# Projection phase: the per-head RMS factor of q and k moves from ScalarE Sqrt plus VectorE reciprocal to one GpSimd power

A Trainium2 kernel in raw Bass, reviewed for correctness before it was run.

## The reference

~~~python
import numpy as np
import jax
import jax.numpy as jnp
def _softmax(x, axis=-1):
    return jax.nn.softmax(x, axis=axis)
def _gelu(x):
    return jax.nn.gelu(x, approximate=True)
def _silu(x):
    return jax.nn.silu(x)
def _sigmoid(x):
    return jax.nn.sigmoid(x)
def _layernorm(x, axis=-1, eps=1e-05):
    m = jnp.mean(x, axis=axis, keepdims=True)
    v = jnp.var(x, axis=axis, keepdims=True)
    return (x - m) / jnp.sqrt(v + eps)
def _scatter_add(tgt, idx, src, axis=0):
    return tgt.at[idx].add(src)
def _segment_sum(src, seg, n):
    return jax.ops.segment_sum(src, seg, n)
kernel_name = 'mk_recurrent_d2_jaxref_r8_56ee85'
def setup_inputs(seed: int=0):
    np.random.seed(seed)
    _w = jnp.asarray
    def _L0_attn_setup():
        import jax, jax.numpy as jnp
        import numpy as np
        import math
        N_HEAD = 8
        N_EMBD = 128
        HEAD_DIM = N_EMBD // N_HEAD // 2
        LAYER_IDX = 4
        LAMBDA_INIT = 0.8 - 0.6 * math.exp(-0.3 * LAYER_IDX)
        RMS_EPS = float(jnp.finfo(jnp.float32).eps)
        LN_EPS = 1e-05
        def rmsnorm(x):
            return x * jax.lax.rsqrt(jnp.mean(x * x, axis=-1, keepdims=True) + RMS_EPS)
        def layernorm(x):
            mu = jnp.mean(x, axis=-1, keepdims=True)
            var = jnp.mean(jnp.square(x - mu), axis=-1, keepdims=True)
            return (x - mu) * jax.lax.rsqrt(var + LN_EPS)
        def rope_tables(T, dim, dtype):
            inv_freq = 1.0 / 10000.0 ** (np.arange(0, dim, 2, dtype=np.float32) / dim)
            t = np.arange(T, dtype=np.float32)
            freqs = np.outer(t, inv_freq)
            return (jnp.asarray(np.cos(freqs), dtype), jnp.asarray(np.sin(freqs), dtype))
        def apply_rotary(x, cos, sin):
            d = x.shape[-1] // 2
            x1, x2 = (x[..., :d], x[..., d:])
            c = cos[None, :, None, :]
            s = sin[None, :, None, :]
            return jnp.concatenate([x1 * c + x2 * s, -x1 * s + x2 * c], axis=-1)
        key = jax.random.key(seed)
        ks = jax.random.split(key, 9)
        B, T, C = (4, 256, N_EMBD)
        scale = 1.0 / math.sqrt(C)
        return {'x': jax.random.normal(ks[0], (B, T, C), jnp.float32), 'Wq': jax.random.normal(ks[1], (C, C), jnp.float32) * scale, 'Wk': jax.random.normal(ks[2], (C, C), jnp.float32) * scale, 'Wv': jax.random.normal(ks[3], (C, C), jnp.float32) * scale, 'Wproj': jax.random.normal(ks[4], (C, C), jnp.float32) * scale, 'lq1': jax.random.normal(ks[5], (HEAD_DIM,), jnp.float32) * 0.1, 'lk1': jax.random.normal(ks[6], (HEAD_DIM,), jnp.float32) * 0.1, 'lq2': jax.random.normal(ks[7], (HEAD_DIM,), jnp.float32) * 0.1, 'lk2': jax.random.normal(ks[8], (HEAD_DIM,), jnp.float32) * 0.1}
    _L0_attn_in = _L0_attn_setup()
    def _L0_ffn_setup():
        import jax, jax.numpy as jnp
        import numpy as np
        BLOCK = 16
        _GRID = jnp.array([0.0, 0.5, 1.0, 1.5, 2.0, 3.0, 4.0, 6.0], dtype=jnp.float32)
        _MID = jnp.array([0.25, 0.75, 1.25, 1.75, 2.5, 3.5, 5.0], dtype=jnp.float32)
        def fp4_quant_dequant(x):
            shape = x.shape
            xb = x.reshape(shape[:-1] + (shape[-1] // BLOCK, BLOCK))
            scale = jnp.max(jnp.abs(xb), axis=-1, keepdims=True) / 6.0
            scale = jnp.maximum(scale, jnp.float32(1e-12))
            xn = xb / scale
            idx = jnp.searchsorted(_MID, jnp.abs(xn))
            q = _GRID[idx] * jnp.sign(xn) * scale
            return q.reshape(shape)
        def fp4_linear(x, w):
            xq = fp4_quant_dequant(x)
            wq = fp4_quant_dequant(w)
            return jnp.einsum('bsk,nk->bsn', xq, wq)
        key = jax.random.key(seed)
        k1, k2, k3, k4 = jax.random.split(key, 4)
        H, I = (128, 352)
        x = jax.random.normal(k1, (4, 512, H), dtype=jnp.float32)
        w_gate = jax.random.normal(k2, (I, H), dtype=jnp.float32) * 0.02
        w_up = jax.random.normal(k3, (I, H), dtype=jnp.float32) * 0.02
        w_down = jax.random.normal(k4, (H, I), dtype=jnp.float32) * 0.02
        return {'x': x, 'w_gate': w_gate, 'w_up': w_up, 'w_down': w_down}
    _L0_ffn_in = _L0_ffn_setup()
    def _L1_attn_setup():
        import jax, jax.numpy as jnp
        import numpy as np
        NUM_HEADS = 16
        EPS = 1e-12
        def _l2norm(t):
            n = jnp.linalg.norm(t, axis=-1, keepdims=True)
            return t / jnp.maximum(n, EPS)
        key = jax.random.key(seed)
        ks = jax.random.split(key, 5)
        N, C, d = (16, 128, 128)
        x = jax.random.normal(ks[0], (N, C, d), dtype=jnp.float32)
        Wq = jax.random.normal(ks[1], (d, d), dtype=jnp.float32) * 0.02
        Wk = jax.random.normal(ks[2], (d, d), dtype=jnp.float32) * 0.02
        Wv = jax.random.normal(ks[3], (d, d), dtype=jnp.float32) * 0.02
        Wo = jax.random.normal(ks[4], (d, d), dtype=jnp.float32) * 0.02
        norm_const = 0.5 * jnp.ones((1, NUM_HEADS, 1, 1), dtype=jnp.float32)
        return {'x': x, 'Wq': Wq, 'Wk': Wk, 'Wv': Wv, 'Wo': Wo, 'norm_const': norm_const}
    _L1_attn_in = _L1_attn_setup()
    def _L1_ffn_setup():
        import jax, jax.numpy as jnp
        import numpy as np
        TOP_K = 2
        key = jax.random.key(seed)
        k0, k1, k2, k3, k4 = jax.random.split(key, 5)
        B, S, H, I, E = (1, 512, 128, 256, 8)
        hidden_states = jax.random.normal(k0, (B, S, H), dtype=jnp.float32)
        wg = jax.random.normal(k1, (E, H), dtype=jnp.float32) * 0.02
        w1 = jax.random.normal(k2, (E, I, H), dtype=jnp.float32) * 0.02
        w3 = jax.random.normal(k3, (E, I, H), dtype=jnp.float32) * 0.02
        w2 = jax.random.normal(k4, (E, H, I), dtype=jnp.float32) * 0.02
        return {'hidden_states': hidden_states, 'wg': wg, 'w1': w1, 'w3': w3, 'w2': w2}
    _L1_ffn_in = _L1_ffn_setup()
    _d = {'L0_attn_x': _L0_attn_in['x'], 'L0_attn_Wq': _L0_attn_in['Wq'], 'L0_attn_Wk': _L0_attn_in['Wk'], 'L0_attn_Wv': _L0_attn_in['Wv'], 'L0_attn_Wproj': _L0_attn_in['Wproj'], 'L0_attn_lq1': _L0_attn_in['lq1'], 'L0_attn_lk1': _L0_attn_in['lk1'], 'L0_attn_lq2': _L0_attn_in['lq2'], 'L0_attn_lk2': _L0_attn_in['lk2'], 'L0_ffn_w_gate': _L0_ffn_in['w_gate'], 'L0_ffn_w_up': _L0_ffn_in['w_up'], 'L0_ffn_w_down': _L0_ffn_in['w_down'], 'L1_attn_Wq': _L1_attn_in['Wq'], 'L1_attn_Wk': _L1_attn_in['Wk'], 'L1_attn_Wv': _L1_attn_in['Wv'], 'L1_attn_Wo': _L1_attn_in['Wo'], 'L1_attn_norm_const': _L1_attn_in['norm_const'], 'L1_ffn_wg': _L1_ffn_in['wg'], 'L1_ffn_w1': _L1_ffn_in['w1'], 'L1_ffn_w3': _L1_ffn_in['w3'], 'L1_ffn_w2': _L1_ffn_in['w2']}
    _x0 = _d['L0_attn_x']
    _d['L0_attn_x'] = jax.random.normal(jax.random.fold_in(jax.random.key(seed), 1), (4, 1024, 128), dtype=_x0.dtype)
    del _x0
    return _d
def reference(L0_attn_x, L0_attn_Wq, L0_attn_Wk, L0_attn_Wv, L0_attn_Wproj, L0_attn_lq1, L0_attn_lk1, L0_attn_lq2, L0_attn_lk2, L0_ffn_w_gate, L0_ffn_w_up, L0_ffn_w_down, L1_attn_Wq, L1_attn_Wk, L1_attn_Wv, L1_attn_Wo, L1_attn_norm_const, L1_ffn_wg, L1_ffn_w1, L1_ffn_w3, L1_ffn_w2):
    def _L0_attn_ref(x, Wq, Wk, Wv, Wproj, lq1, lk1, lq2, lk2):
        import jax, jax.numpy as jnp
        import numpy as np
        import math
        N_HEAD = 8
        N_EMBD = 128
        HEAD_DIM = N_EMBD // N_HEAD // 2
        LAYER_IDX = 4
        LAMBDA_INIT = 0.8 - 0.6 * math.exp(-0.3 * LAYER_IDX)
        RMS_EPS = float(jnp.finfo(jnp.float32).eps)
        LN_EPS = 1e-05
        def rmsnorm(x):
            return x * jax.lax.rsqrt(jnp.mean(x * x, axis=-1, keepdims=True) + RMS_EPS)
        def layernorm(x):
            mu = jnp.mean(x, axis=-1, keepdims=True)
            var = jnp.mean(jnp.square(x - mu), axis=-1, keepdims=True)
            return (x - mu) * jax.lax.rsqrt(var + LN_EPS)
        def rope_tables(T, dim, dtype):
            inv_freq = 1.0 / 10000.0 ** (np.arange(0, dim, 2, dtype=np.float32) / dim)
            t = np.arange(T, dtype=np.float32)
            freqs = np.outer(t, inv_freq)
            return (jnp.asarray(np.cos(freqs), dtype), jnp.asarray(np.sin(freqs), dtype))
        def apply_rotary(x, cos, sin):
            d = x.shape[-1] // 2
            x1, x2 = (x[..., :d], x[..., d:])
            c = cos[None, :, None, :]
            s = sin[None, :, None, :]
            return jnp.concatenate([x1 * c + x2 * s, -x1 * s + x2 * c], axis=-1)
        B, T, C = x.shape
        H, hd = (N_HEAD, HEAD_DIM)
        q = (x @ Wq.T).reshape(B, T, 2 * H, hd)
        k = (x @ Wk.T).reshape(B, T, 2 * H, hd)
        v = (x @ Wv.T).reshape(B, T, H, 2 * hd)
        cos, sin = rope_tables(T, hd, x.dtype)
        q = apply_rotary(rmsnorm(q), cos, sin)
        k = apply_rotary(rmsnorm(k), cos, sin)
        q = jnp.transpose(q, (0, 2, 1, 3)) * (1.0 / math.sqrt(hd))
        k = jnp.transpose(k, (0, 2, 1, 3))
        v = jnp.transpose(v, (0, 2, 1, 3))
        scores = jnp.einsum('bhqd,bhkd->bhqk', q, k)
        causal = jnp.tril(jnp.ones((T, T), bool))
        scores = jnp.where(causal[None, None], scores, -jnp.inf)
        attn = jax.nn.softmax(scores.astype(jnp.float32), axis=-1).astype(scores.dtype)
        attn = attn.reshape(B, H, 2, T, T)
        lam1 = jnp.exp(jnp.sum(lq1 * lk1))
        lam2 = jnp.exp(jnp.sum(lq2 * lk2))
        lam = lam1 - lam2 + LAMBDA_INIT
        attn = attn[:, :, 0] - lam * attn[:, :, 1]
        out = jnp.einsum('bhqk,bhkd->bhqd', attn, v)
        out = layernorm(out) * (1.0 - LAMBDA_INIT)
        out = jnp.transpose(out, (0, 2, 1, 3)).reshape(B, T, C)
        return out @ Wproj.T
    def _L0_ffn_ref(x, w_gate, w_up, w_down):
        import jax, jax.numpy as jnp
        import numpy as np
        BLOCK = 16
        _GRID = jnp.array([0.0, 0.5, 1.0, 1.5, 2.0, 3.0, 4.0, 6.0], dtype=jnp.float32)
        _MID = jnp.array([0.25, 0.75, 1.25, 1.75, 2.5, 3.5, 5.0], dtype=jnp.float32)
        def fp4_quant_dequant(x):
            shape = x.shape
            xb = x.reshape(shape[:-1] + (shape[-1] // BLOCK, BLOCK))
            scale = jnp.max(jnp.abs(xb), axis=-1, keepdims=True) / 6.0
            scale = jnp.maximum(scale, jnp.float32(1e-12))
            xn = xb / scale
            idx = jnp.searchsorted(_MID, jnp.abs(xn))
            q = _GRID[idx] * jnp.sign(xn) * scale
            return q.reshape(shape)
        def fp4_linear(x, w):
            xq = fp4_quant_dequant(x)
            wq = fp4_quant_dequant(w)
            return jnp.einsum('bsk,nk->bsn', xq, wq)
        gate = fp4_linear(x, w_gate)
        y = fp4_linear(x, w_up)
        h = jax.nn.silu(gate) * y
        return fp4_linear(h, w_down)
    def _L1_attn_ref(x, Wq, Wk, Wv, Wo, norm_const):
        import jax, jax.numpy as jnp
        import numpy as np
        NUM_HEADS = 16
        EPS = 1e-12
        def _l2norm(t):
            n = jnp.linalg.norm(t, axis=-1, keepdims=True)
            return t / jnp.maximum(n, EPS)
        N, C, d = x.shape
        H = NUM_HEADS
        hd = d // H
        def proj(W):
            return (x @ W.T).reshape(N, C, H, hd).transpose(0, 2, 1, 3)
        q = _l2norm(proj(Wq))
        k = _l2norm(proj(Wk))
        v = proj(Wv)
        v = v / jnp.power(jnp.float32(C), jax.nn.sigmoid(norm_const))
        kv = jnp.einsum('nhcd,nhce->nhde', k, v)
        attn = jnp.einsum('nhcd,nhde->nhce', q, kv)
        out = attn.transpose(0, 2, 1, 3).reshape(N, C, d)
        return out @ Wo.T
    def _L1_ffn_ref(hidden_states, wg, w1, w3, w2):
        import jax, jax.numpy as jnp
        import numpy as np
        TOP_K = 2
        orig_shape = hidden_states.shape
        H = orig_shape[-1]
        E = wg.shape[0]
        x = hidden_states.reshape(-1, H)
        router_logits = x @ wg.T
        probs = jax.nn.softmax(router_logits, axis=-1)
        topk_w, topk_idx = jax.lax.top_k(probs, TOP_K)
        topk_w = topk_w / jnp.sum(topk_w, axis=-1, keepdims=True)
        expert_w = jnp.sum(jax.nn.one_hot(topk_idx, E, dtype=x.dtype) * topk_w[..., None], axis=1)
        h1 = jnp.einsum('th,eih->tei', x, w1)
        h3 = jnp.einsum('th,eih->tei', x, w3)
        y = jnp.einsum('tei,ehi->teh', jax.nn.silu(h1) * h3, w2)
        out = jnp.einsum('te,teh->th', expert_w, y)
        return out.reshape(orig_shape)
    x = L0_attn_x
    xn = _layernorm(x, axis=-1)
    s = _L0_attn_ref(xn, L0_attn_Wq, L0_attn_Wk, L0_attn_Wv, L0_attn_Wproj, L0_attn_lq1, L0_attn_lk1, L0_attn_lq2, L0_attn_lk2)
    g = _silu(_L0_ffn_ref(xn, L0_ffn_w_gate, L0_ffn_w_up, L0_ffn_w_down))
    x = x + s * g
    xn = _layernorm(x, axis=-1)
    s = _L1_attn_ref(xn, L1_attn_Wq, L1_attn_Wk, L1_attn_Wv, L1_attn_Wo, L1_attn_norm_const)
    g = _silu(_L1_ffn_ref(xn, L1_ffn_wg, L1_ffn_w1, L1_ffn_w3, L1_ffn_w2))
    x = x + s * g
    return x
_drawn_inputs = setup_inputs
def setup_inputs(seed=0):
    import zlib
    import numpy as np
    out = dict(_drawn_inputs(seed))
    spreads = {'L1_attn_norm_const': (0.5, 0.6)}
    factors = {'L0_attn_Wq': 8.0,
     'L0_attn_Wk': 8.0,
     'L0_attn_Wv': 8.0,
     'L0_attn_Wproj': 8.0,
     'L0_attn_lq1': 8.0,
     'L0_attn_lk1': 8.0,
     'L0_attn_lq2': 8.0,
     'L0_attn_lk2': 8.0,
     'L0_ffn_w_gate': 8.0,
     'L0_ffn_w_up': 8.0,
     'L0_ffn_w_down': 8.0,
     'L1_attn_Wq': 8.0,
     'L1_attn_Wk': 8.0,
     'L1_attn_Wv': 8.0,
     'L1_attn_Wo': 8.0,
     'L1_ffn_wg': 8.0,
     'L1_ffn_w1': 8.0,
     'L1_ffn_w3': 8.0,
     'L1_ffn_w2': 8.0}
    for name, (base, spread) in spreads.items():
        noise = np.random.default_rng([zlib.crc32(name.encode()), seed]).standard_normal(out[name].shape)
        drawn = base * np.exp(spread * noise) if base else spread * noise
        out[name] = jnp.asarray(drawn.astype(out[name].dtype))
    for name, factor in factors.items():
        out[name] = (out[name] * factor).astype(out[name].dtype)
    return out
~~~

## The kernel before

This version passed the check below.

Parts that the change does not touch are left out, as marked.

~~~python
import math
from contextlib import ExitStack, contextmanager
import numpy as np
import concourse.bass as bass
from concourse import mybir
F32 = mybir.dt.float32
F16 = mybir.dt.float16
U32 = mybir.dt.uint32
ALU = mybir.AluOpType
ACT = mybir.ActivationFunctionType
AX = mybir.AxisListType
ds = bass.ds
P = 128
BATCH, T, C = 4, 1024, 128
TILES = BATCH * T // P
GT = 4
GROUPS = TILES // GT
GN = GT * P
HEADS0 = 8
SUB = 2 * HEADS0
HD = 8
QUADS = 4
RB = P // QUADS
KB = T // P
QC = 512
NQC = T // QC
INNER = 352
BLK = 16
ICH = [(0, 128), (128, 128), (256, 96)]
HEADS1 = 16
EXPERTS, EI = 8, 256
SETS, SET = 2, BATCH // 2
SLOTS = (SET * 2 * T + EXPERTS * (P - 1)) // P
ROW = C + 1
BODY = 6
TRIO = BODY // 2
BODIES = SETS * SLOTS // BODY
SPARE = BODY * P
ROUND_MAGIC = 1.5 * 2.0 ** 23
LAMBDA_INIT = 0.8 - 0.6 * math.exp(-0.3 * 4)
RMS_EPS = float(np.finfo(np.float32).eps)
LN_EPS = 1e-5
FP4_MAGIC = 2.0 ** 22
FP4_SHRINK = 1.0 - 2.0 ** -22
MAGNITUDE_BITS = 0x7FFFFFFF
# ... lines 46 to 56 left out
def phase(nc, label):
    sems = []
    with ExitStack() as ctx:
        def sb(name, cols, dt=F32):
            return ctx.enter_context(nc.sbuf_tensor(f"{label}_{name}", [P, cols], dt))[:, :]
        def bank(name, banks=1, dt=F32):
            return ctx.enter_context(nc.psum_tensor(f"{label}_{name}", [P, banks * (512 if dt == F32 else 1024)], dt))[:, :]
        def sem(name):
            sems.append(nc.alloc_semaphore(name=f"{label}_{name}"))
# ... lines 66 to 69 left out
def setup_phase(nc, io, m):
    with phase(nc, "setup") as (sb, bank, sem), ExitStack() as ctx:
# ... lines 72 to 108 left out
        def _(act):
# ... lines 110 to 119 left out
            act.wait_ge(small_in, 16 * 6)
            nc.scalar.activation(nexp, ncst, ACT.Exp, scale=-1.0).then_inc(act_small, 1)
            act.wait_ge(norm_step, 2)
            nc.scalar.activation(ndiv, nsig, ACT.Exp, scale=-math.log(T)).then_inc(act_small, 1)
            act.wait_ge(x_in, 16 * BATCH)
        @block.gpsimd
        def _(pool):
            nc.gpsimd.memset(m.ident, 0.0).then_inc(const_made, 1)
            nc.gpsimd.memset(m.block_mask, 1.0).then_inc(const_made, 1)
            pool.wait_ge(const_made, 2)
            nc.gpsimd.affine_select(out=m.ident, in_=m.ident, compare_op=ALU.not_equal, fill=1.0, base=0,
                                    pattern=[[-1, P]], channel_multiplier=1).then_inc(ident_made, 1)
            heads = m.block_mask.rearrange("p (h d) -> p h d", d=HD)
            nc.gpsimd.affine_select(out=heads, in_=heads, compare_op=ALU.is_ge, fill=0.0, base=0,
                                    pattern=[[-HD, HEADS1], [0, HD]], channel_multiplier=1).then_inc(const_made, 1)
            pool.wait_ge(const_made, 3)
            nc.gpsimd.affine_select(out=heads, in_=heads, compare_op=ALU.is_ge, fill=0.0, base=HD - 1,
                                    pattern=[[HD, HEADS1], [0, HD]], channel_multiplier=-1).then_inc(const_made, 1)
        @block.vector
        def _(dve):
            nc.vector.memset(fp4_nat, 0.0).then_inc(zeroed, 1)
            nc.vector.memset(m.eps_ln, LN_EPS)
            nc.vector.memset(m.eps_rms, RMS_EPS)
            nc.vector.memset(m.eps_head, LN_EPS / (1.0 - LAMBDA_INIT) ** 2)
            nc.vector.memset(m.lam, 1.0).then_inc(lam_step, 1)
# ... lines 145 to 159 left out
            dve.wait_ge(norm_step, 1)
            nc.vector.reciprocal(nsig, nexp).then_inc(norm_step, 1)
            dve.wait_ge(w_in, 16 * 15)
            src = fp4_nat.rearrange("p (b k) -> p b k", k=BLK)
# ... lines 164 to 167 left out
            then(nc.vector.tensor_scalar(fscale, amax, 1.0 / 6.0, 1e-12, ALU.mult, ALU.max), 3)
            then(nc.vector.reciprocal(fratio, fscale), 4)
            ratios = fq.rearrange("p (b k) -> p b k", k=BLK)
            then(nc.vector.scalar_tensor_tensor(out=ratios, in0=src, scalar=FP4_SHRINK, in1=bcast(fratio, 2, BLK),
# ... lines 172 to 201 left out
                for src, rows, cols in job:
                    last = nc.tensor.transpose(turn[j % 4][0:cols, at:at + rows], src, m.ident[0:rows, 0:rows])
                    at += rows
                last.then_inc(turned, 1)
def project_phase(nc, io, m):
    with phase(nc, "project") as (sb, bank, sem), ExitStack() as ctx:
        HQK = 2 * SUB
        stats, moments = sb("stats", GT * 6), sb("moments", GT * 2)
        sdev, rstd, pad = sb("sdev", GT), sb("rstd", GT), sb("pad", 1)
        xn = [sb(f"xn{i}", GN) for i in range(2)]
        xn_t = [sb(f"xn_t{i}", GN) for i in range(2)]
        sq = sb("qk_square", GT * HQK * HD)
        ssum, sroot, rrms = sb("qk_sum", GT * HQK), sb("qk_root", GT * HQK), sb("qk_rrms", GT * HQK)
        qkn = sb("qk_normed", GT * HQK * HD)
        qcos, qsin = sb("qk_cos", GT * HQK * HD), sb("qk_sin", GT * HQK * HD)
        rot = [sb(f"rotated_{n}", GT * SUB * HD) for n in "qk"]
        parts = [[sb(f"parts_{n}{i}", GT * SUB * RB, F16) for n in "qk"] for i in range(2)]
        ps_xt = bank("ps_xt")
        ps_qkv = bank("ps_qkv", 4)
        ps_turn = [bank(f"ps_turn{i}", 1, F16) for i in range(2)]
        normed, x_turned, xt_kept = sem("normed"), sem("x_turned"), sem("xt_kept")
        xn_saved = [sem(f"xn_saved{i}") for i in range(2)]
        stat_made, mom_made, sdev_made, rstd_made = (sem(n) for n in ("stat_made", "mom_made", "sdev_made", "rstd_made"))
        qkv_made, squared, v_kept = sem("qkv_made"), sem("squared"), sem("v_kept")
        summed, rooted, rrms_made, qk_normed = (sem(n) for n in ("summed", "rooted", "rrms_made", "qk_normed"))
        cos_made, sin_made = sem("cos_made"), sem("sin_made")
        rotated, q_high, k_high, q_low, k_low = (sem(n) for n in ("rotated", "q_high", "k_high", "q_low", "k_low"))
        qk_turned = [sem(f"qk_turned{i}") for i in range(QUADS)]
        qk_kept = [sem(f"qk_kept{i}") for i in range(QUADS)]
        qkv4 = ps_qkv.rearrange("p (t c) -> p t c", c=512)
        qk_psum = qkv4[:, :, 0:2 * C].rearrange("p t (h d) -> p t h d", d=HD)
        part = [[x.rearrange("p (h s d) -> p h s d", s=4, d=HD) for x in pair] for pair in parts]
        rot_h = [x.rearrange("p (h d) -> p h d", d=HD) for x in rot]
        def rope(half, at):
            r = m.rope[:, half * GT * HD:(half + 1) * GT * HD].rearrange("p (t k) -> p t k", k=HD)
            return bcast(r[:, :, at:at + HD // 2], 2, 2 * HQK)
        def halves(x):
            return x.rearrange("p (t n d) -> p t n d", t=GT, d=HD // 2)
        def run(eng, body):
            def turn(u, odd, inner=False):
                body(*[(u + d, (odd + d) % 2) if inner or 0 <= u + d < GROUPS else None for d in (2, 1, 0, -1)])
            for u in range(-2, 1):
                turn(u, u % 2)
            with eng.Fori(0, GROUPS // 2 - 2) as it:
                turn(2 * it + 1, 1, True)
                turn(2 * it + 2, 0, True)
            for u in range(GROUPS - 3, GROUPS + 1):
                turn(u, u % 2)
        block = ctx.enter_context(nc.Block())
        @block.vector
        def _(dve):
            def body(a, b, c, d):
                if c:
                    g, odd = c
                    dve.wait_ge(qk_normed, g + 1)
                    nc.vector.tensor_tensor(halves(qcos), halves(qkn), rope(odd, 0), ALU.mult).then_inc(cos_made, 1)
                if a:
                    g, odd = a
                    once(dve, normed, g)
                    for j in range(GT):
                        ins = nc.vector.bn_stats(stats[:, 6 * j:6 * j + 6], m.x[:, ds(g * GN + j * P, P)])
                    ins.then_inc(stat_made, 1)
                    dve.wait_ge(stat_made, g + 1)
                    nc.vector.memset(pad, 0.0)
                    for j in range(GT):
                        ins = nc.vector.bn_aggr(moments[:, 2 * j:2 * j + 2], stats[:, 6 * j:6 * j + 6])
                    ins.then_inc(mom_made, 1)
                if c:
                    g, odd = c
                    dve.wait_ge(cos_made, g + 1)
                    dve.wait_ge(sin_made, g + 1)
                    once(dve, k_low, g)
                    cs = qcos.rearrange("p (t w h s d) -> p t w h s d", t=GT, w=2, s=2, d=HD // 2)
                    sn = qsin.rearrange("p (t w h s d) -> p t w h s d", t=GT, w=2, s=2, d=HD // 2)
                    for w in range(2):
                        r = rot[w].rearrange("p (t h s d) -> p t h s d", t=GT, s=2, d=HD // 2)
                        nc.vector.tensor_tensor(r[:, :, :, 0], cs[:, :, w, :, 0], sn[:, :, w, :, 1], ALU.add)
                        ins = nc.vector.tensor_tensor(r[:, :, :, 1], cs[:, :, w, :, 1], sn[:, :, w, :, 0], ALU.subtract)
                    ins.then_inc(rotated, 1)
                if b:
                    g, odd = b
                    dve.wait_ge(squared, g + 1)
                    nc.vector.tensor_reduce(ssum, sq.rearrange("p (n d) -> p n d", d=HD), AX.X, ALU.add).then_inc(summed, 1)
                if c:
                    g, odd = c
                    dve.wait_ge(q_high, g + 1)
                    nc.vector.tensor_tensor(part[odd][0][:, :, 2:4], bcast(rot_h[0], 2, 2), part[odd][0][:, :, 0:2],
                                            ALU.subtract).then_inc(q_low, 1)
                if b:
                    g, odd = b
                    dve.wait_ge(rooted, g + 1)
                    nc.vector.reciprocal(rrms, sroot).then_inc(rrms_made, 1)
                    dve.wait_ge(rrms_made, g + 1)
                    dve.wait_ge(v_kept, g + 1)
                    nc.vector.tensor_tensor(qkn.rearrange("p (t h d) -> p t h d", t=GT, d=HD), qk_psum,
                                            bcast(rrms.rearrange("p (t h) -> p t h", t=GT), 3, HD),
                                            ALU.mult).then_inc(qk_normed, 1)
                if a:
                    g, odd = a
                    dve.wait_ge(sdev_made, g + 1)
                    nc.vector.reciprocal(rstd, sdev).then_inc(rstd_made, 1)
                    dve.wait_ge(rstd_made, g + 1)
                    once(dve, xn_saved[odd], (g - odd) * 8)
                    once(dve, x_turned, g - 1)
                    for j in range(GT):
                        ins = nc.vector.tensor_scalar(xn[odd][:, j * P:(j + 1) * P], m.x[:, ds(g * GN + j * P, P)],
                                                      moments[:, 2 * j:2 * j + 1], rstd[:, j:j + 1], ALU.subtract, ALU.mult)
                    ins.then_inc(normed, 1)
            run(dve, body)
        @block.sync
        def _(sp):
            with sp.Fori(0, GROUPS // 2) as it:
                for half in range(2):
                    sp.wait_ge(normed, 2 * it + half + 1)
                    sp.dma_start(m.xn[:, ds((2 * it + half) * GN, GN)], xn[half]).then_inc(xn_saved[half], 16)
            for half in range(2):
                sp.wait_ge(xn_saved[half], 16 * GROUPS // 2)
        @block.gpsimd
        def _(pool):
            def body(a, b, c, d):
                if c:
                    g, odd = c
                    pool.wait_ge(qk_normed, g + 1)
                    nc.gpsimd.tensor_tensor(halves(qsin), halves(qkn), rope(odd, HD // 2), ALU.mult).then_inc(sin_made, 1)
                    pool.wait_ge(k_high, g + 1)
                    nc.gpsimd.tensor_tensor(part[odd][1][:, :, 1::2], bcast(rot_h[1], 2, 2), part[odd][1][:, :, 0::2],
                                            ALU.subtract).then_inc(k_low, 1)
            run(pool, body)
        @block.scalar
        def _(act):
            def keep(group, q):
                g, odd = group
                act.wait_ge(qk_turned[q], g + 1)
                dst = m.qk[:, ds((g - odd) * (QUADS * T) + q * 2 * T, 2 * T)].rearrange("p (w n) -> p w n", w=2)
                nc.scalar.activation(dst[:, :, odd * GN:(odd + 1) * GN], ps_turn[q % 2].rearrange("p (w n) -> p w n", w=2),
                                     ACT.Copy).then_inc(qk_kept[q], 1)
            def body(a, b, c, d):
                if a:
                    g, odd = a
                    act.wait_ge(mom_made, g + 1)
                    nc.scalar.activation(sdev, moments.rearrange("p (t k) -> p t k", k=2)[:, :, 1], ACT.Sqrt,
                                         bias=m.eps_ln[:, 0:1]).then_inc(sdev_made, 1)
                if b:
                    g, odd = b
                    act.wait_ge(qkv_made, g + 1)
                    nc.scalar.activation(sq.rearrange("p (t c) -> p t c", t=GT), qkv4[:, :, 0:2 * C],
                                         ACT.Square).then_inc(squared, 1)
                    dst = m.v[:, ds((g - odd) * (T // 2), T)].rearrange("p (q t d) -> p t q d", q=QUADS, d=RB)
                    nc.scalar.activation(dst[:, odd * GT:(odd + 1) * GT],
                                         qkv4[:, :, 2 * C:3 * C].rearrange("p t (q d) -> p t q d", d=RB),
                                         ACT.Copy).then_inc(v_kept, 1)
                if d:
                    keep(d, 0)
                if c:
                    g, odd = c
                    act.wait_ge(rotated, g + 1)
                    nc.scalar.activation(part[odd][0][:, :, 0:2], bcast(rot_h[0], 2, 2), ACT.Copy).then_inc(q_high, 1)
                if b:
                    g, odd = b
                    act.wait_ge(summed, g + 1)
                    nc.scalar.activation(sroot, ssum, ACT.Sqrt, bias=m.eps_rms[:, 0:1], scale=1.0 / HD).then_inc(rooted, 1)
                if c:
                    g, odd = c
                    nc.scalar.activation(part[odd][1][:, :, 0::2], bcast(rot_h[1], 2, 2), ACT.Copy).then_inc(k_high, 1)
                if d:
                    for q in range(1, QUADS):
                        keep(d, q)
                if a:
                    g, odd = a
                    act.wait_ge(x_turned, g + 1)
                    nc.scalar.activation(xn_t[odd], ps_xt, ACT.Copy).then_inc(xt_kept, 1)
            run(act, body)
        @block.tensor
        def _(pe):
            def body(a, b, c, d):
                if b:
                    g, odd = b
                    pe.wait_ge(xt_kept, g + 1)
                    once(pe, qk_normed, g)
                    once(pe, v_kept, g)
                    for j in range(GT):
                        ins = nc.tensor.matmul(qkv4[:, j, 0:3 * C], xn_t[odd][:, j * P:(j + 1) * P],
                                               m.att_w[:, 0:3 * C], start=True, stop=True)
                    ins.then_inc(qkv_made, 1)
                if d:
                    g, odd = d
                    pe.wait_ge(q_low, g + 1)
                    pe.wait_ge(k_low, g + 1)
                    for q in range(QUADS):
                        if q >= 2:
                            pe.wait_ge(qk_kept[q - 2], g + 1)
                        else:
                            once(pe, qk_kept[q + 2], g)
                        for w in range(2):
                            for j in range(GT):
                                src = parts[odd][w][:, j * SUB * RB + q * P:j * SUB * RB + (q + 1) * P]
                                ins = nc.tensor.transpose(ps_turn[q % 2][:, w * GN + j * P:w * GN + (j + 1) * P], src, m.ident16)
                        ins.then_inc(qk_turned[q], 1)
                if a:
                    g, odd = a
                    pe.wait_ge(normed, g + 1)
                    once(pe, xt_kept, g)
                    for j in range(GT):
                        ins = nc.tensor.transpose(ps_xt[:, j * P:(j + 1) * P], xn[odd][:, j * P:(j + 1) * P], m.ident)
                    ins.then_inc(x_turned, 1)
            run(pe, body)
def chunk_blocks():
    return [(qc, j, max(0, j * P - qc * QC), j * P >= qc * QC)
            for qc in range(NQC) for j in range((qc + 1) * QC // P)]
BLOCKS = chunk_blocks()
NB = len(BLOCKS)
NS = 2 * NB
LAST = [max(n for n, blk in enumerate(BLOCKS) if blk[0] == qc) for qc in range(NQC)]
QT = QC // P
def fp4_part(nc, dve, part, src, buf, out, floor, steps, count):
    amax, scale, inverse, power = buf
    blocks = src.rearrange("p (b k) -> p b k", k=BLK)
    outb = out.rearrange("p (b k) -> p b k", k=BLK)
    if part == 0:
        nc.vector.tensor_reduce(amax, blocks, AX.X, ALU.max, apply_absolute_value=True).then_inc(steps[0], 1)
        dve.wait_ge(steps[0], count)
        nc.vector.tensor_scalar(scale, amax, 1.0 / 6.0, floor, ALU.mult, ALU.max).then_inc(steps[1], 1)
        dve.wait_ge(steps[1], count)
        return nc.vector.reciprocal(inverse, scale).then_inc(steps[2], 1)
    if part == 1:
        dve.wait_ge(steps[2], count)
        return nc.vector.scalar_tensor_tensor(out=outb, in0=blocks, scalar=FP4_SHRINK, in1=bcast(inverse, 2, BLK),
                                              op0=ALU.mult, op1=ALU.mult).then_inc(steps[3], 1)
    if part == 2:
        dve.wait_ge(steps[3], count)
        nc.vector.tensor_scalar(power.bitcast(U32), out.bitcast(U32), MAGNITUDE_BITS, None, ALU.bitwise_and).then_inc(steps[4], 1)
        dve.wait_ge(steps[4], count)
        nc.vector.tensor_scalar(power, power, 1.5, FP4_MAGIC, ALU.max, ALU.mult).then_inc(steps[5], 1)
        dve.wait_ge(steps[5], count)
        return nc.vector.tensor_tensor(out, out, power, ALU.add).then_inc(steps[6], 1)
    dve.wait_ge(steps[6], count)
    nc.vector.tensor_tensor(out, out, power, ALU.subtract).then_inc(steps[7], 1)
    dve.wait_ge(steps[7], count)
    return nc.vector.tensor_tensor(outb, outb, bcast(scale, 2, BLK), ALU.mult)
def attention_phase(nc, io, m):
    with phase(nc, "attend") as (sb, bank, sem), ExitStack() as ctx:
        ITER = BATCH * QUADS // 2
        STEPS = 2 * NS
        LATE = STEPS + 24
        PROBS = 8
        qk_slot = [sb(f"qk_slot{i}", 2 * T, F16) for i in range(2)]
        v_slot = [sb(f"v_slot{i}", KB * 2 * RB) for i in range(2)]
        prob = [sb(f"prob{i}", 2 * QC) for i in range(PROBS)]
        o_t = [sb(f"o_t{i}", QC) for i in range(2)]
        rden, o_part = sb("rden", QT * QUADS), sb("o_part", QT * QUADS * 2 * HD)
        xq = sb("xq", GN)
        x_buf = [sb(f"xq_{n}", GN // BLK) for n in ("amax", "scale", "inverse")] + [sb("xq_power", GN)]
        xq_t = [sb(f"xq_t{i}", P) for i in range(2)]
        th, h, hq = sb("gate_tanh", INNER), sb("hidden", INNER), sb("hq", INNER)
        h_buf = [sb(f"hq_{n}", INNER // BLK) for n in ("amax", "scale", "inverse")] + [sb("hq_power", INNER)]
        hq_t = sb("hq_t", 3 * P)
        ty, causal = sb("down_tanh", P), sb("causal", P)
# ... lines 459 to 500 left out
        def _(sp):
# ... lines 502 to 520 left out
            sp.wait_ge(w_in, 16 * 5)
        @block.gpsimd
        def _(pool):
            def stage_v(w, slot):
                src = m.v[:, ds(w * KB * RB, KB * RB)].rearrange("p (j h d) -> p j h d", h=2, d=2 * HD)
                nc.gpsimd.tensor_copy(v4[slot][:, :, :, 0:2 * HD], src).then_inc(v_staged[slot], 1)
            def mask(w, n):
                for head in range(2):
                    pool.wait_ge(exp_made[2 * n + head], w + 1)
                    part = prob2[(2 * n + head) % PROBS][:, :, 0:P]
                    nc.gpsimd.tensor_tensor(part, part, bcast(causal, 1, 2), ALU.mult).then_inc(masked[n], 1)
            def quad(w, slot, last=False):
                for n, (qc, _, _, edge) in enumerate(BLOCKS):
# ... lines 534 to 536 left out
                    if edge:
                        mask(w, n)
            nc.gpsimd.memset(zeros, 0.0).then_inc(zero_made, 1)
            for slot in range(2):
                nc.gpsimd.memset(v_slot[slot], 0.0).then_inc(v_blank, 1)
            nc.gpsimd.memset(causal, 1.0).then_inc(v_blank, 1)
            pool.wait_ge(v_blank, 3)
            nc.gpsimd.affine_select(out=causal, in_=causal, compare_op=ALU.is_ge, fill=0.0, base=0,
                                    pattern=[[1, P]], channel_multiplier=-1).then_inc(v_blank, 1)
            for slot in range(2):
                nc.gpsimd.memset(v4[slot][:, :, :, 2 * HD:2 * HD + 1], 1.0).then_inc(v_blank, 1)
            pool.wait_ge(v_blank, 6)
            stage_v(0, 0)
# ... lines 550 to 557 left out
        def _(act):
            def place(it, n):
                if n < STEPS:
# ... lines 561 to 568 left out
                    nc.scalar.activation(prob2[k % PROBS][:, :, 0:cols], s2[k % 2][:, :, 0:cols], ACT.Exp,
                                         scale=HD ** -0.5).then_inc(exp_made[k], 1)
                if (i := tile_at(n, 19)) is not None:
                    act.wait_ge(gate_made, 4 * it + i + 1)
                    nc.scalar.activation(th, ps_gate[:, 0:INNER], ACT.Tanh, scale=0.5).then_inc(th_made, 1)
                if (i := tile_at(n, 35)) is not None:
                    act.wait_ge(down_made, 4 * it + i + 1)
                    nc.scalar.activation(ty, ps_x[:, 0:P], ACT.Tanh, scale=0.25).then_inc(ty_made, 1)
            run(act, place)
        @block.vector
        def _(dve):
# ... lines 580 to 583 left out
            def join_o(w, qc):
                maps = ps_x.rearrange("p (q d) -> p q d", d=RB)
                dve.wait_ge(o_turned[qc], w + 1)
                nc.vector.reciprocal(rden, maps[:, :, 2 * HD]).then_inc(den_made[qc], 1)
                dve.wait_ge(den_made[qc], w + 1)
                nc.vector.tensor_tensor(rden, rden, m.lam, ALU.mult).then_inc(den_lam[qc], 1)
# ... lines 590 to 710 left out
ROUTE_STEPS = 21
# ... lines 712 to 717 left out
def linear_phase(nc, io, m):
    with phase(nc, "linear") as (sb, bank, sem), ExitStack() as ctx:
        TB = T // P
        HT = 2
        PARTS = TB // HT
        NH = TB * HEADS0
# ... lines 724 to 734 left out
        LG, SG, TS = TB * EXPERTS, SET * TB * EXPERTS, SET * TB
# ... lines 736 to 748 left out
        w2_loaded, w_turned, w_kept = sem("w2_loaded"), sem("w_turned"), sem("w_kept")
        hsum_made, centred, squared, hvar_made, hdev_made, hrstd_made, head_normed = (sem(n) for n in (
            "hsum_made", "centred", "squared", "hvar_made", "hdev_made", "hrstd_made", "head_normed"))
        y_turned, yt_kept, proj_made, gated, x1_made = (sem(n) for n in (
            "y_turned", "yt_kept", "proj_made", "gated", "x1_made"))
# ... lines 754 to 804 left out
        def _(dve):
# ... lines 806 to 811 left out
            def head_var(u):
                dve.wait_ge(squared, u + 1)
                nc.vector.tensor_reduce(hvar, heads(sq), AX.X, ALU.add).then_inc(hvar_made, 1)
            def head_norm(u):
                dve.wait_ge(hdev_made, u + 1)
                nc.vector.reciprocal(hrstd, hdev).then_inc(hrstd_made, 1)
                dve.wait_ge(hrstd_made, u + 1)
                once(dve, y_turned, u)
# ... lines 820 to 838 left out
            def norm(u):
                dve.wait_ge(sdev_made, u + 1)
                nc.vector.reciprocal(rstd, sdev).then_inc(rstd_made, 1)
                dve.wait_ge(rstd_made, u + 1)
                for j in range(TB):
# ... lines 844 to 869 left out
            def norm_qk(u, part):
                dve.wait_ge(nroot_made[part], u + 1)
                nc.vector.tensor_scalar(nroot, nroot, 1e-12, None, ALU.max).then_inc(nmax_made[part], 1)
                dve.wait_ge(nmax_made[part], u + 1)
                nc.vector.reciprocal(nrec, nroot).then_inc(nrec_made[part], 1)
                dve.wait_ge(nrec_made[part], u + 1)
                dve.wait_ge(v_kept[part], u + 1)
# ... lines 877 to 957 left out
            spell_bodies()
        @block.gpsimd
        def _(pool):
            def add_x(u):
                pool.wait_ge(gated, u + 1)
                nc.gpsimd.tensor_tensor(batch(m.x, u), batch(m.x, u), prod, ALU.add).then_inc(x1_made, 1)
            def scatter(u):
                pool.wait_ge(row_copied, 16 * u + 16)
# ... lines 966 to 968 left out
            for c in range(2):
                nc.gpsimd.iota(m.rows[c].bitcast(U32).rearrange("p (t c) -> p t c", c=ROW)[:, :, C], pattern=[[2 * P, TILES]],
                               base=SPARE + c * P, channel_multiplier=1).then_inc(row_marked, 1)
            nc.gpsimd.memset(before, 1.0).then_inc(const_made, 1)
            nc.gpsimd.memset(earlier, 1.0).then_inc(const_made, 1)
            nc.gpsimd.iota(tile_no.rearrange("p (j e) -> p j e", e=EXPERTS), pattern=[[1, SLOTS], [0, EXPERTS]], base=0,
                           channel_multiplier=0)
            pool.wait_ge(const_made, 3)
            nc.gpsimd.affine_select(out=before, in_=before, compare_op=ALU.is_ge, fill=0.0, base=-1,
                                    pattern=[[1, P]], channel_multiplier=-1).then_inc(const_made, 1)
            grid8 = earlier.rearrange("p (a b) -> p a b", b=EXPERTS)
            nc.gpsimd.affine_select(out=grid8, in_=grid8, compare_op=ALU.is_ge, fill=0.0, base=-1,
                                    pattern=[[1, EXPERTS], [-1, EXPERTS]], channel_multiplier=0).then_inc(const_made, 1)
            def turn(u, heads=True, tokens=True, result=True):
# ... lines 983 to 991 left out
        def _(act):
            def square_heads(u):
                act.wait_ge(centred, u + 1)
                nc.scalar.activation(sq, xc, ACT.Square).then_inc(squared, 1)
            def head_dev(u):
                act.wait_ge(hvar_made, u + 1)
                nc.scalar.activation(hdev, hvar, ACT.Sqrt, bias=m.eps_head[:, 0:1],
                                     scale=1.0 / (2 * HD * (1.0 - LAMBDA_INIT) ** 2)).then_inc(hdev_made, 1)
            def keep_y(u):
                act.wait_ge(y_turned, u + 1)
                nc.scalar.activation(y_t, ps_f, ACT.Copy).then_inc(yt_kept, 1)
            def dev(u):
                act.wait_ge(mom_made, u + 1)
                nc.scalar.activation(sdev, moments.rearrange("p (t k) -> p t k", k=2)[:, :, 1], ACT.Sqrt,
                                     bias=m.eps_ln[:, 0:1]).then_inc(sdev_made, 1)
            def keep_x(u):
                act.wait_ge(x_turned, u + 1)
                nc.scalar.activation(xt, ps_f, ACT.Copy).then_inc(xt_kept, 1)
            def square_qk(u, part):
# ... lines 1011 to 1015 left out
                nc.scalar.activation(qk_sq.rearrange("p (t c) -> p t c", t=HT), bank_pair(part)[:, :, 0:2 * C],
                                     ACT.Square).then_inc(qk_squared[part], 1)
                nc.scalar.activation(v[:, part * HT * P:(part + 1) * HT * P].rearrange("p (t c) -> p t c", t=HT),
                                     bank_pair(part)[:, :, 2 * C:3 * C], ACT.Copy).then_inc(v_kept[part], 1)
            def root_qk(u, part):
                act.wait_ge(nsum_made[part], u + 1)
                nc.scalar.activation(nroot, nsum, ACT.Sqrt).then_inc(nroot_made[part], 1)
            def keep_q(u):
                act.wait_ge(q_turned, u + 1)
# ... lines 1025 to 1168 left out
def expert_phase(nc, io, out, m):
    with phase(nc, "expert") as (sb, bank, sem), ExitStack() as ctx:
        SB = BODY
        TT = 4
        HANDS = SET * T // P // TT
        READY = -(-SLOTS // SB) + 1
        EARLY = 4
# ... lines 1176 to 1193 left out
        goal_kept, goal_set, y_sent = ([sem(f"{n}{i}") for i in range(2)] for n in ("goal_kept", "goal_set", "y_sent"))
        y_loaded, weighed1, weighed2, summed, ty_made, gated, scaled, res_made, stored = (
            [sem(f"{n}{k}") for k in range(HANDS)] for n in (
                "y_loaded", "weighed1_", "weighed2_", "summed", "ty_made", "gated", "scaled", "res_made", "stored"))
        send_go = sem("send_go")
        slot_v = m.slots.rearrange("(n j p) c -> n p j c", j=TRIO, p=P)
# ... lines 1200 to 1204 left out
        FIRST_SENT = (-(-SLOTS // TRIO) + 1) // 2, -(-SLOTS // TRIO) // 2
# ... lines 1206 to 1221 left out
        def _(sp):
# ... lines 1223 to 1232 left out
            def load_y(k, n):
                once(sp, summed[k], n)
                sp.dma_start(by_tile(y_in[k]), y_v[:, ds(2 * first_tile(k, n), 2 * TT)]).then_inc(y_loaded[k], 16)
            def store(k, n):
                sp.wait_ge(res_made[k], n + 1)
                sp.dma_start(out_v[:, ds(first_tile(k, n), TT)], by_tile(res[k])).then_inc(stored[k], 16)
            SECOND = SLOTS // SB
# ... lines 1240 to 1269 left out
            for k, n in last_hands:
                sp.wait_ge(y_loaded[k], 16 * n + 16)
                sp.wait_ge(stored[k], 16 * n + 16)
        @block.gpsimd
        def _(pool):
            def send(b, i):
                pool.wait_ge(goal_kept[i], b + 1)
                once(pool, y_sent[i], 16 * TRIO * b)
                pool.sem_inc(send_go, 1)
                nc.gpsimd.tensor_copy(goal_now[i], goal[:, ds(BODY * b + TRIO * i, TRIO)]).then_inc(goal_set[i], 1)
                pool.wait_ge(goal_set[i], b + 1)
                for j in range(TRIO):
# ... lines 1282 to 1285 left out
            def weigh_first(k, n):
                pool.wait_ge(weigh, 4)
                pool.wait_ge(y_loaded[k], 16 * n + 16)
                nc.gpsimd.tensor_tensor(choice(k, 0), choice(k, 0), bcast(tiles_of(w_1, k, n), 2, C), ALU.mult).then_inc(weighed1[k], 1)
            def add_x(k, n):
                pool.wait_ge(scaled[k], n + 1)
                nc.gpsimd.tensor_tensor(res[k], res[k], m.x[:, ds(first_tile(k, n) * P, TT * P)], ALU.add).then_inc(res_made[k], 1)
            nc.gpsimd.iota(spare, pattern=[[P, BODY]], base=0, channel_multiplier=1).then_inc(spare_made, 1)
            later = range(SET * T // P, TILES)
            for b in range(EARLY):
# ... lines 1296 to 1314 left out
        def _(dve):
# ... lines 1316 to 1332 left out
            def weighted_sum(k, n):
# ... lines 1334 to 1336 left out
                dve.wait_ge(weighed2[k], n + 1)
                nc.vector.tensor_tensor(by_tile(y_sum[k]), choice(k, 0), choice(k, 1), ALU.add).then_inc(summed[k], 1)
            def finish(k, n):
                dve.wait_ge(ty_made[k], n + 1)
# ... lines 1341 to 1370 left out
            dve.wait_ge(weigh, 2)
            nc.vector.reciprocal(w_1, w_1).then_inc(weigh, 1)
            dve.wait_ge(weigh, 3)
            nc.vector.tensor_tensor(w_2, gap_exp, w_1, ALU.mult).then_inc(weigh, 1)
# ... lines 1375 to 1378 left out
        def _(act):
# ... lines 1380 to 1385 left out
            def gate(k, n):
                act.wait_ge(summed[k], n + 1)
                nc.scalar.activation(ty[k], y_sum[k], ACT.Tanh, scale=0.25).then_inc(ty_made[k], 1)
            def pairs(b, first=False, last=False, tok=None):
                for s in range(SB):
                    act.wait_ge(h_made[s], b + 1)
                    nc.scalar.activation(th[s % 3], ps_h[s % 3][:, 0:EI], ACT.Tanh, scale=0.5).then_inc(th_made[s], 1)
                    if s + 2 < SB:
                        keep_x(b, s + 2)
# ... lines 1395 to 1474 left out
def build(nc, io, out):
    with ExitStack() as ctx:
        def sb(name, cols, dt=F32, ctx=ctx):
            return ctx.enter_context(nc.sbuf_tensor(name, [P, cols], dt))[:, :]
        m = Memory()
        m.slots = nc.dram_tensor("slots", (SETS * SLOTS * P, ROW), F32, kind="Internal").ap()
        m.outputs = nc.dram_tensor("expert_outputs", (SPARE + 2 * BATCH * T, C), F32, kind="Internal").ap()
        m.x, m.xn, m.v = (sb(n, BATCH * T) for n in ("x", "xn_all", "v_all"))
        m.att_w = sb("att_w", 8 * P)
        m.ident, m.block_mask = sb("ident", P), sb("block_mask", P)
        m.eps_ln, m.eps_rms, m.eps_head = sb("eps_ln", 1), sb("eps_rms", 1), sb("eps_head", 1)
        m.w13_in, m.wg_in = sb("w13_in", EXPERTS * 2 * EI), sb("router_in", P)
        with ExitStack() as layer0:
# ... lines 1488 to 1502 left out
_INS = ["L0_attn_x", "L0_attn_Wq", "L0_attn_Wk", "L0_attn_Wv", "L0_attn_Wproj", "L0_attn_lq1", "L0_attn_lk1",
# ... lines 1504 to 1509 left out
def kernel(**inputs):
# ... lines 1511 to 1517 left out
    for name, a in arrays.items():
        io[name] = nc.dram_tensor(name, a.shape, F32, kind="ExternalInput").ap()
    out = nc.dram_tensor("out", (BATCH, T, C), F32, kind="ExternalOutput").ap()
# ... lines 1521 to 1523 left out
~~~

## The change

The projection phase needs 1/rms for every q and k head of a group. Instead of a ScalarE square root followed by a VectorE reciprocal, GpSimd raises the mean square to the power -0.5 in one `tensor_tensor`, with the exponent held in `sroot`. The division by `HD` moves into the `scale` of the Square activation, so `ssum` is already the mean. This takes one step off ScalarE and one off VectorE and shortens the wait chain of the pipelined loop.

~~~diff
--- before.py
+++ after.py
@@ -288,10 +288,8 @@
                     nc.vector.tensor_tensor(part[odd][0][:, :, 2:4], bcast(rot_h[0], 2, 2), part[odd][0][:, :, 0:2],
                                             ALU.subtract).then_inc(q_low, 1)
                 if b:
                     g, odd = b
-                    dve.wait_ge(rooted, g + 1)
-                    nc.vector.reciprocal(rrms, sroot).then_inc(rrms_made, 1)
                     dve.wait_ge(rrms_made, g + 1)
                     dve.wait_ge(v_kept, g + 1)
                     nc.vector.tensor_tensor(qkn.rearrange("p (t h d) -> p t h d", t=GT, d=HD), qk_psum,
                                             bcast(rrms.rearrange("p (t h) -> p t h", t=GT), 3, HD),
@@ -322,11 +320,18 @@
                 if c:
                     g, odd = c
                     pool.wait_ge(qk_normed, g + 1)
                     nc.gpsimd.tensor_tensor(halves(qsin), halves(qkn), rope(odd, HD // 2), ALU.mult).then_inc(sin_made, 1)
+                if b:
+                    g, odd = b
+                    pool.wait_ge(summed, g + 1)
+                    nc.gpsimd.tensor_tensor(rrms, ssum, sroot, ALU.pow).then_inc(rrms_made, 1)
+                if c:
+                    g, odd = c
                     pool.wait_ge(k_high, g + 1)
                     nc.gpsimd.tensor_tensor(part[odd][1][:, :, 1::2], bcast(rot_h[1], 2, 2), part[odd][1][:, :, 0::2],
                                             ALU.subtract).then_inc(k_low, 1)
+            nc.gpsimd.memset(sroot, -0.5)
             run(pool, body)
         @block.scalar
         def _(act):
             def keep(group, q):
@@ -344,9 +349,9 @@
                 if b:
                     g, odd = b
                     act.wait_ge(qkv_made, g + 1)
                     nc.scalar.activation(sq.rearrange("p (t c) -> p t c", t=GT), qkv4[:, :, 0:2 * C],
-                                         ACT.Square).then_inc(squared, 1)
+                                         ACT.Square, scale=HD ** -0.5).then_inc(squared, 1)
                     dst = m.v[:, ds((g - odd) * (T // 2), T)].rearrange("p (q t d) -> p t q d", q=QUADS, d=RB)
                     nc.scalar.activation(dst[:, odd * GT:(odd + 1) * GT],
                                          qkv4[:, :, 2 * C:3 * C].rearrange("p t (q d) -> p t q d", d=RB),
                                          ACT.Copy).then_inc(v_kept, 1)
@@ -355,12 +360,8 @@
                 if c:
                     g, odd = c
                     act.wait_ge(rotated, g + 1)
                     nc.scalar.activation(part[odd][0][:, :, 0:2], bcast(rot_h[0], 2, 2), ACT.Copy).then_inc(q_high, 1)
-                if b:
-                    g, odd = b
-                    act.wait_ge(summed, g + 1)
-                    nc.scalar.activation(sroot, ssum, ACT.Sqrt, bias=m.eps_rms[:, 0:1], scale=1.0 / HD).then_inc(rooted, 1)
                 if c:
                     g, odd = c
                     nc.scalar.activation(part[odd][1][:, :, 0::2], bcast(rot_h[1], 2, 2), ACT.Copy).then_inc(k_high, 1)
                 if d:
~~~

## The check

The check is the build for the chip, then a run in the instruction-level simulator with its race detector on. The run must end, and the outputs must be finite and agree with the reference within bounds. The ways it can end:

A. it passes
B. a data race: two accesses to the same memory (SBUF, PSUM or DRAM) that nothing orders, a PSUM bank conflict among them
C. a semaphore race: a wait that different increments can meet, or an increment or clear that is not ordered with a wait and can change what the wait sees
D. deadlock or hang: instructions wait on each other for ever, whether the build finds the cycle, the simulator stops, or the run times out
E. NaN or inf turns up in an output or on the way
F. wrong values: finite, but they differ from the reference by more than the check allows
G. a read of memory that was never written or still holds another tile's data, or an access out of bounds
H. the build refuses the kernel: no space, an operand or instruction that the hardware rules do not allow, or a check of the builder such as low-precision accumulation
I. the chip stops the program with an error

## The review, before the run

**`sroot`, the exponent tile (least trust).** Its only writer is `nc.gpsimd.memset(sroot, -0.5)`, which has no `then_inc`. Its reader is `nc.gpsimd.tensor_tensor(rrms, ssum, sroot, ALU.pow)` on the same engine.

Tracing `run` on Pool: at u=-2 only `a` is set, and Pool has no `a` branch. At u=-1, b is group 0, so Pool executes `pool.wait_ge(summed, 1)` and then the power. The power is therefore the next Pool engine instruction after the memset.

The wait between them is on `summed`. VectorE raises it after ScalarE's Square, which follows PE's matmul. No Pool completion enters that chain, so no semaphore orders the memset's write before the first power's read. Only program order does. From group 1 on, the chain `rrms_made` → `qk_normed` → Pool's wait covers the memset, so only the first trip is exposed.

Does program order suffice? On silicon it probably does. The Trainium skill's GPSIMD Engine Reference has each Q7 core serve its own 16 partitions, and both instructions are lane-wise.

The rest of this kernel, however, puts a semaphore on every visible same-engine read after write, on Pool too. Examples are `memset(m.ident, 0.0).then_inc(const_made, 1)` with `pool.wait_ge(const_made, 2)` before a lane-wise `affine_select`, and the `v_blank` waits for `causal`. The removed code did the same with `reciprocal(rrms, sroot).then_inc(rrms_made, 1)` and its wait. That consistency suggests the race detector demands a semaphore here as well. The long time gap before `summed` arrives does not help a detector that goes by ordering.

**`rrms`.** Pool writes it and VectorE reads it after `dve.wait_ge(rrms_made, g + 1)`. For overwriting, Pool's c branch waits `qk_normed >= u+1` before the power for group u+1, so the reader of group u has finished. Safe.

**`ssum`.** VectorE's next reduce comes after its wait on `rrms_made` for the previous group, which the power raises on completion. Safe.

**`sq`.** ScalarE no longer waits on `summed`. Its next Square waits `qkv_made`; PE waits `qk_normed` of the previous group first, and that follows the reduce. Safe.

**PSUM `ps_qkv`.** VectorE still waits `v_kept` after both ScalarE reads, and PE still waits `qk_normed` and `v_kept`. No new bank overlap.

**Counts.** b takes each group 0..GROUPS-1 once, so Pool raises `rrms_made` GROUPS times. The wait values are g+1 on both sides. `rooted` is now unused, which is harmless.

**Deadlock.** In one turn Pool does `sin_made`, then the power, then `k_low`. VectorE does `rotated` (needs this turn's `sin_made` and the previous turn's `k_low`), then `summed`, then waits `rrms_made`. ScalarE gives `squared` before it waits `rotated`, and gives `k_high` after. The power needs only `summed`, and nothing before `summed` needs this turn's `k_low`. No cycle.

**Shapes.** `rrms`, `ssum` and `sroot` are all [128, GT*HQK] fp32 in SBUF, so Pool touches no PSUM.

**Numerics.** `scale=HD ** -0.5` inside Square gives x²/8, so the sum over 8 is the mean. `RMS_EPS` is dropped, but it is about 1.2e-7 against mean squares of order 64, so the change is negligible. Zero or negative `ssum` is not a practical case.

**Operation support.** `ALU.pow` as a GpSimd `tensor_tensor` appears nowhere else in the code shown, so a refusal at build is possible. The explicit exponent tile looks like a deliberate fit to a supported form.

Repair: put a `then_inc` on the memset and a Pool wait before `run(pool, body)`.

Chances: A 0.26, B 0.60, C 0.01, D 0.02, E 0.01, F 0.02, G 0.01, H 0.06, I 0.01.

Forecast: B.

## The result

The version failed with a data race.

~~~text
RaceCondition: Single-core race (core 0)
READ(project_qk_root) without proper synchronization with prior op WRITE(project_qk_root) which is Pool instruction #11, but this READ is only synchronized with Pool instructions through #10.
Prior Instruction I-526 :  PL Memset out=[dt.float32@project_qk_root_set:[[128, 128], [1, 128]]] mode=Const constant=3204448256 
Current Instruction I-528 :  PL TensorTensor wait:S[project_summed]>=1 out=[dt.float32@project_qk_rrms_set:[[128, 128], [1, 128]]] in=[dt.float32@project_qk_sum_set:[[128, 128], [1, 128]], dt.float32@project_qk_root_set:[[128, 128], [1, 128]]] op=AluOpType.pow  update:S[project_rrms_made]++1
~~~

## The repair

A later version passed the same check. Against the failing version:

~~~diff
--- before.py
+++ after.py
@@ -324,19 +324,20 @@
                 if b:
                     g, odd = b
                     pool.wait_ge(summed, g + 1)
                     nc.gpsimd.tensor_tensor(rrms, ssum, sroot, ALU.pow).then_inc(rrms_made, 1)
                 if c:
                     g, odd = c
                     pool.wait_ge(k_high, g + 1)
                     nc.gpsimd.tensor_tensor(part[odd][1][:, :, 1::2], bcast(rot_h[1], 2, 2), part[odd][1][:, :, 0::2],
                                             ALU.subtract).then_inc(k_low, 1)
-            nc.gpsimd.memset(sroot, -0.5)
+            nc.gpsimd.memset(sroot, -0.5).then_inc(rooted, 1)
+            pool.wait_ge(rooted, 1)
             run(pool, body)
         @block.scalar
         def _(act):
             def keep(group, q):
                 g, odd = group
                 act.wait_ge(qk_turned[q], g + 1)
                 dst = m.qk[:, ds((g - odd) * (QUADS * T) + q * 2 * T, 2 * T)].rearrange("p (w n) -> p w n", w=2)
                 nc.scalar.activation(dst[:, :, odd * GN:(odd + 1) * GN], ps_turn[q % 2].rearrange("p (w n) -> p w n", w=2),
                                      ACT.Copy).then_inc(qk_kept[q], 1)
~~~

## Why

**The fault.** The change gives `sroot` a new role: it now holds the exponent of the power. Its only write is `nc.gpsimd.memset(sroot, -0.5)`, which raises no semaphore. Its reader, on the same engine, is `nc.gpsimd.tensor_tensor(rrms, ssum, sroot, ALU.pow).then_inc(rrms_made, 1)`. The only wait between the two is `pool.wait_ge(summed, g + 1)`.

**How the message arises.** `run` calls `body` with (u+2, u+1, u, u-1) for a, b, c, d.

- At u=-2 only `a` is set, and Pool has no `a` branch.
- At u=-1, `a` is 1 and `b` is 0, so Pool reaches the power with g=0 and waits for `summed` at 1.

That is the instruction the tool prints: `wait:S[project_summed]>=1`, reading `project_qk_root` and updating `S[project_rrms_made]`. The prior instruction is the `PL Memset` on `project_qk_root_set` with `constant=3204448256`. That number is 0xBF000000, which is -0.5 in fp32. The shapes agree too: GT*HQK = 4*32 = 128 columns.

The wait on `summed` cannot stand in for an ordering with the memset:

- VectorE raises `summed` after waiting on `squared`.
- ScalarE raises `squared` after `qkv_made`.
- PE raises `qkv_made` after `xt_kept`.
- That in turn comes from `x_turned` and `normed`.

No Pool completion in this phase enters this chain before the first power. The read is therefore ordered after earlier Pool work only. The tool says so: the memset is Pool #11, and the read "is only synchronized with Pool instructions through #10". Being on one engine, in program order, did not count as an ordering for this pair in this detector.

Before the change, ScalarE wrote `sroot` with `.then_inc(rooted, 1)`, and VectorE read it after `dve.wait_ge(rooted, g + 1)`. Both went out in the change, and the new writer got no counterpart.

**The repair.** The two changed lines are the whole repair:

- `nc.gpsimd.memset(sroot, -0.5).then_inc(rooted, 1)` signals that the write is done.
- `pool.wait_ge(rooted, 1)` before `run(pool, body)` holds Pool until then.

`rooted` has no other user left in the phase, so one increment meets one wait of 1. The wait stands ahead of every trip. `sroot` is never written again, so the one wait covers all GROUPS reads. This is a cure, because the read now depends on the completion of the write. It is not a rearrangement that merely hides the pair from the checker.

The rest of the change stands untouched in the version that passed: the power on Pool, `scale=HD ** -0.5` in the Square, and the missing `RMS_EPS`. The power is the reader in the reported pair, but none of these had to change for the check to pass.

**Not settled.** The output reports one offending pair only. It does not show whether the detector would also have reported the power of later groups. By then VectorE has waited on `rrms_made` and Pool has waited on `qk_normed`. It also does not show which earlier instructions make up Pool #1 to #10.

## On a chip

Harm on a chip looks unlikely but is not shown. The Trainium skill's GPSIMD Engine Reference reports stale reads when a Pool instruction reads partitions that a different core wrote just before, whereas here each core reads only partitions it wrote itself. That page does not say whether one core's read can overtake its own write, so leaning on the long wait for `summed` is timing and not a guarantee.

## The review in hindsight

The review was right, and it named the exact pair. The deciding step was tracing `run` on Pool: u=-2 does nothing, and u=-1 runs the power for group 0. It then followed the only wait, `summed`, back through VectorE, ScalarE and PE and found that "No Pool completion enters that chain".

Its second support was the kernel's own habit of putting a semaphore on every visible same-engine read after write, such as the `const_made` waits before `affine_select`. That was evidence that program order does not satisfy the detector. It also separated the checker's view from the likely behaviour of the chip, and its proposed repair is the one that later passed.

The statement that "only the first trip is exposed" was reasoned from the semaphore chain and is not confirmed, because the output reports only one pair. The doubt about `ALU.pow` on GpSimd as an operation the build might refuse is closed by the passing version.

## What to carry to other kernels

When a change moves a tile's writer to another engine or turns the tile into a constant, check that the first read has a wait that leads back to an increment that cannot be raised before the new write has completed, or, on one engine, that an explicit drain stands between the two. In a kernel with hand-placed semaphores, a memset and a read on the same engine need an ordering wait or an explicit drain between them as well, since the detector did not accept program order here. A wait that stands between the two helps only if its chain of increments leads back to one that cannot be raised before the write has completed, however late the wait is met. Trace the first trip in particular, before any later semaphore chain could cover the write.
